# Edge-pass scalar columns moved from the Vector engine to the Scalar engine, and a second PSUM buffer for the per-item sums of the last softmax pass

A Trainium2 kernel in raw Bass, reviewed for correctness before it was run.

## The reference

~~~python
import numpy as np
import jax
import jax.numpy as jnp
def _softmax(x, axis=-1):
    return jax.nn.softmax(x, axis=axis)
def _gelu(x):
    return jax.nn.gelu(x, approximate=True)
def _silu(x):
    return jax.nn.silu(x)
def _sigmoid(x):
    return jax.nn.sigmoid(x)
def _layernorm(x, axis=-1, eps=1e-05):
    m = jnp.mean(x, axis=axis, keepdims=True)
    v = jnp.var(x, axis=axis, keepdims=True)
    return (x - m) / jnp.sqrt(v + eps)
def _scatter_add(tgt, idx, src, axis=0):
    return tgt.at[idx].add(src)
def _segment_sum(src, seg, n):
    return jax.ops.segment_sum(src, seg, n)
kernel_name = 'mk_gnn_preln_d4_gnn_r8_78c9fd'
def setup_inputs(seed: int=0):
    np.random.seed(seed)
    _w = jnp.asarray
    def _rec_inputs():
        import jax
        import jax.numpy as jnp
        _gk = jax.random.key(seed)
        x = -0.000202 + 1 * jax.random.normal(jax.random.fold_in(_gk, 1), (6250, 64), jnp.float32)
        _s = jax.random.randint(jax.random.fold_in(_gk, 2), (100000,), 0, 6250, jnp.int32)
        _d = jax.random.randint(jax.random.fold_in(_gk, 3), (100000,), 0, 6250, jnp.int32)
        _loop = jnp.arange(6250, dtype=jnp.int32)
        src = jnp.concatenate([_s, _d, _loop])
        dst = jnp.concatenate([_d, _s, _loop])
        _o = jnp.argsort(dst, stable=True)
        src = src[_o]
        dst = dst[_o]
        edge_type_16 = jax.random.randint(jax.random.fold_in(_gk, 13), (206250,), 0, 16, jnp.int32)
        edge_type_32 = jax.random.randint(jax.random.fold_in(_gk, 14), (206250,), 0, 32, jnp.int32)
        edge_weight = 9.9816e-05 + 0.999782 * jax.random.normal(jax.random.fold_in(_gk, 15), (206250,), jnp.float32)
        return (x, src, dst, edge_type_16, edge_type_32, edge_weight)
    x, src, dst, edge_type_16, edge_type_32, edge_weight = _rec_inputs()
    def _L0_gnn_setup():
        import jax, jax.numpy as jnp
        import numpy as np
        N_NODES = 12500
        N_EDGES = 156250
        D_FEAT = 64
        def _segment_softmax(vals, idx, num_segments):
            seg_max = jax.ops.segment_max(vals, idx, num_segments=num_segments)
            e = jnp.exp(vals - seg_max[idx])
            seg_sum = jax.ops.segment_sum(e, idx, num_segments=num_segments)
            return e / seg_sum[idx]
        key = jax.random.key(seed)
        k1, k2, k3 = jax.random.split(key, 3)
        x = jax.random.normal(k1, (N_NODES, D_FEAT), dtype=jnp.float32)
        edge_index = jax.random.randint(k2, (2, N_EDGES), 0, N_NODES, dtype=jnp.int32)
        edge_attrs = jax.random.normal(k3, (N_EDGES,), dtype=jnp.float32)
        return {'x': x, 'edge_index': edge_index, 'edge_attrs': edge_attrs}
    _L0_gnn_all = _L0_gnn_setup()
    _L0_gnn_in = {k: v for k, v in _L0_gnn_all.items() if k in ()}
    del _L0_gnn_all
    def _L1_gnn_setup():
        import jax, jax.numpy as jnp
        import numpy as np
        N_NODES = 6250
        N_EDGES = 100000
        D_FEAT = 64
        N_LAYERS = 2
        EPS = 1e-12
        def _agnn_layer(h, src, dst, beta, n_nodes):
            norm = jnp.sqrt(jnp.sum(h * h, axis=-1, keepdims=True))
            nh = h / jnp.maximum(norm, EPS)
            cos = jnp.sum(nh[src] * nh[dst], axis=-1)
            e = beta * cos
            m = jax.ops.segment_max(e, dst, num_segments=n_nodes)
            ee = jnp.exp(e - m[dst])
            den = jax.ops.segment_sum(ee, dst, num_segments=n_nodes)
            p = ee / den[dst]
            out = jax.ops.segment_sum(h[src] * p[:, None], dst, num_segments=n_nodes)
            return jax.nn.relu(out)
        key = jax.random.key(seed)
        k1, k2, k3 = jax.random.split(key, 3)
        x = jax.random.normal(k1, (N_NODES, D_FEAT), dtype=jnp.float32)
        src = jax.random.randint(k2, (N_EDGES,), 0, N_NODES, dtype=jnp.int64)
        dst = jax.random.randint(k3, (N_EDGES,), 0, N_NODES, dtype=jnp.int64)
        beta = jnp.ones((N_LAYERS,), dtype=jnp.float32)
        return {'x': x, 'src': src, 'dst': dst, 'beta': beta}
    _L1_gnn_all = _L1_gnn_setup()
    _L1_gnn_in = {k: v for k, v in _L1_gnn_all.items() if k in ('beta',)}
    del _L1_gnn_all
    def _L2_gnn_setup():
        import jax, jax.numpy as jnp
        import numpy as np
        N_NODES = 12500
        N_EDGES = 125000
        D_IN = 64
        D_OUT = 64
        N_RELS = 16
        key = jax.random.key(seed)
        k1, k2, k3, k4, k5 = jax.random.split(key, 5)
        feat = jax.random.normal(k1, (N_NODES, D_IN), dtype=jnp.float32)
        weight = jax.random.normal(k2, (N_RELS, D_IN, D_OUT), dtype=jnp.float32) * 0.05
        src = jax.random.randint(k3, (N_EDGES,), 0, N_NODES)
        dst = jax.random.randint(k4, (N_EDGES,), 0, N_NODES)
        etypes = jax.random.randint(k5, (N_EDGES,), 0, N_RELS)
        return {'feat': feat, 'weight': weight, 'src': src, 'dst': dst, 'etypes': etypes}
    _L2_gnn_all = _L2_gnn_setup()
    _L2_gnn_in = {k: v for k, v in _L2_gnn_all.items() if k in ('weight',)}
    del _L2_gnn_all
    def _L3_gnn_setup():
        import jax, jax.numpy as jnp
        import numpy as np
        N_NODES = 12500
        N_EDGES = 125000
        IN_F = 64
        OUT_F = 64
        N_REL = 32
        N_BASES = 30
        key = jax.random.key(seed)
        k = jax.random.split(key, 8)
        node_features = jax.random.normal(k[0], (N_NODES, IN_F), dtype=jnp.float32)
        senders = jax.random.randint(k[1], (N_EDGES,), 0, N_NODES, dtype=jnp.int32)
        receivers = jax.random.randint(k[2], (N_EDGES,), 0, N_NODES, dtype=jnp.int32)
        relation_types = jax.random.randint(k[3], (N_EDGES,), 0, N_REL, dtype=jnp.int32)
        basis = jax.random.normal(k[4], (N_BASES, IN_F, OUT_F), dtype=jnp.float32) * 0.01
        coeff = jax.random.normal(k[5], (N_REL, N_BASES), dtype=jnp.float32) * 0.01
        self_weight = jax.random.normal(k[6], (IN_F, OUT_F), dtype=jnp.float32) * 0.01
        bias = jnp.zeros((OUT_F,), dtype=jnp.float32)
        return {'node_features': node_features, 'senders': senders, 'receivers': receivers, 'relation_types': relation_types, 'basis': basis, 'coeff': coeff, 'self_weight': self_weight, 'bias': bias}
    _L3_gnn_all = _L3_gnn_setup()
    _L3_gnn_in = {k: v for k, v in _L3_gnn_all.items() if k in ('basis', 'coeff', 'self_weight', 'bias')}
    del _L3_gnn_all
    return {'x': x, 'src': src, 'dst': dst, 'edge_type_16': edge_type_16, 'edge_type_32': edge_type_32, 'edge_weight': edge_weight, 'L1_gnn_beta': _L1_gnn_in['beta'], 'L2_gnn_weight': _L2_gnn_in['weight'], 'L3_gnn_basis': _L3_gnn_in['basis'], 'L3_gnn_coeff': _L3_gnn_in['coeff'], 'L3_gnn_self_weight': _L3_gnn_in['self_weight'], 'L3_gnn_bias': _L3_gnn_in['bias']}
def reference(x, src, dst, edge_type_16, edge_type_32, edge_weight, L1_gnn_beta, L2_gnn_weight, L3_gnn_basis, L3_gnn_coeff, L3_gnn_self_weight, L3_gnn_bias):
    import jax
    import jax.numpy as jnp
    def _L0_gnn_ref(x, edge_index, edge_attrs):
        import jax, jax.numpy as jnp
        import numpy as np
        N_NODES = 12500
        N_EDGES = 156250
        D_FEAT = 64
        def _segment_softmax(vals, idx, num_segments):
            seg_max = jax.ops.segment_max(vals, idx, num_segments=num_segments)
            e = jnp.exp(vals - seg_max[idx])
            seg_sum = jax.ops.segment_sum(e, idx, num_segments=num_segments)
            return e / seg_sum[idx]
        n = x.shape[0]
        from_, to_ = (edge_index[0], edge_index[1])
        incoming_norm = _segment_softmax(edge_attrs, to_, n)
        outgoing_norm = _segment_softmax(edge_attrs, from_, n)
        norm = jnp.sqrt(incoming_norm * outgoing_norm)
        messages = norm[:, None] * x[from_]
        return jax.ops.segment_sum(messages, to_, num_segments=n)
    def _L1_gnn_ref(x, src, dst, beta):
        import jax, jax.numpy as jnp
        import numpy as np
        N_NODES = 6250
        N_EDGES = 100000
        D_FEAT = 64
        N_LAYERS = 2
        EPS = 1e-12
        def _agnn_layer(h, src, dst, beta, n_nodes):
            norm = jnp.sqrt(jnp.sum(h * h, axis=-1, keepdims=True))
            nh = h / jnp.maximum(norm, EPS)
            cos = jnp.sum(nh[src] * nh[dst], axis=-1)
            e = beta * cos
            m = jax.ops.segment_max(e, dst, num_segments=n_nodes)
            ee = jnp.exp(e - m[dst])
            den = jax.ops.segment_sum(ee, dst, num_segments=n_nodes)
            p = ee / den[dst]
            out = jax.ops.segment_sum(h[src] * p[:, None], dst, num_segments=n_nodes)
            return jax.nn.relu(out)
        n_nodes = x.shape[0]
        h = x
        for i in range(beta.shape[0]):
            h = _agnn_layer(h, src, dst, beta[i], n_nodes)
        return h
    def _L2_gnn_ref(feat, weight, src, dst, etypes):
        import jax, jax.numpy as jnp
        import numpy as np
        N_NODES = 12500
        N_EDGES = 125000
        D_IN = 64
        D_OUT = 64
        N_RELS = 16
        h = feat[src]
        n_rels = weight.shape[0]
        e, d_out = (h.shape[0], weight.shape[2])
        def step(m, rw):
            r, w_r = rw
            mask = jnp.where(etypes == r, 1.0, 0.0).astype(h.dtype)
            m = m + mask[:, None] * (h @ w_r)
            return (m, None)
        m0 = jnp.zeros((e, d_out), dtype=h.dtype)
        m, _ = jax.lax.scan(step, m0, (jnp.arange(n_rels), weight))
        out = jax.ops.segment_sum(m, dst, num_segments=feat.shape[0])
        return out
    def _L3_gnn_ref(node_features, senders, receivers, relation_types, basis, coeff, self_weight, bias):
        import jax, jax.numpy as jnp
        import numpy as np
        N_NODES = 12500
        N_EDGES = 125000
        IN_F = 64
        OUT_F = 64
        N_REL = 32
        N_BASES = 30
        num_nodes = node_features.shape[0]
        n_edges = senders.shape[0]
        rel_weights = jnp.einsum('rb,bio->rio', coeff, basis)
        src_features = node_features[senders]
        seg_ids = receivers * N_REL + relation_types
        agg = jax.ops.segment_sum(src_features, seg_ids, num_segments=num_nodes * N_REL)
        agg = agg.reshape(num_nodes, N_REL, node_features.shape[1])
        aggregated = jnp.einsum('nri,rio->no', agg, rel_weights)
        ones = jnp.ones((n_edges,), dtype=node_features.dtype)
        in_degree = jax.ops.segment_sum(ones, receivers, num_segments=num_nodes)
        in_degree = jnp.maximum(in_degree, 1.0)
        out = aggregated / in_degree[:, None]
        out = out + node_features @ self_weight
        out = out + bias
        return out
    edge_index = jnp.stack([src, dst])
    h = jnp.maximum(_layernorm(x, axis=-1), 0.0)
    x = x + _L0_gnn_ref(h, edge_index, edge_weight)
    h = jnp.maximum(_layernorm(x, axis=-1), 0.0)
    x = x + _L1_gnn_ref(h, src, dst, L1_gnn_beta)
    h = jnp.maximum(_layernorm(x, axis=-1), 0.0)
    x = x + _L2_gnn_ref(h, L2_gnn_weight, src, dst, edge_type_16)
    h = jnp.maximum(_layernorm(x, axis=-1), 0.0)
    x = x + _L3_gnn_ref(h, src, dst, edge_type_32, L3_gnn_basis, L3_gnn_coeff, L3_gnn_self_weight, L3_gnn_bias)
    return x
_drawn_inputs = setup_inputs
def setup_inputs(seed=0):
    import zlib
    import numpy as np
    out = dict(_drawn_inputs(seed))
    spreads = {'L1_gnn_beta': (1.0, 0.6), 'L3_gnn_bias': (0.0, 0.1)}
    factors = {'L3_gnn_basis': 25.092, 'L3_gnn_coeff': 24.135}
    for name, (base, spread) in spreads.items():
        noise = np.random.default_rng([zlib.crc32(name.encode()), seed]).standard_normal(out[name].shape)
        drawn = base * np.exp(spread * noise) if base else spread * noise
        out[name] = jnp.asarray(drawn.astype(out[name].dtype))
    for name, factor in factors.items():
        out[name] = (out[name] * factor).astype(out[name].dtype)
    return out
~~~

## The kernel before

This version passed the check below.

Parts that the change does not touch are left out, as marked.

~~~python
import concourse.bass as bass
from concourse import mybir
from contextlib import ExitStack
F32 = mybir.dt.float32
BF16 = mybir.dt.bfloat16
I32 = mybir.dt.int32
ALU = mybir.AluOpType
ACT = mybir.ActivationFunctionType
AX = mybir.AxisListType.X
P = 128
ITEMS = 6
RING = 6
LONG = 12
PART = 3
CREDIT = 16
D = 64
ROW = D + 1
FIELDS = 6
PER_BANK = 7
BIG = float(2 ** 100)
MARK = float(2 ** 20)
LN_EPS = 1e-5
TURNS = 4
NORM_EPS = 1e-12
RANGE = 40.0
# ... lines 26 to 74 left out
def gnn_program(nc, x, src, dst, type_a, type_b, weight, beta, w_a, basis, coeff, w_self, bias, out):
    pl = Plan(x.shape[0], src.shape[0], w_a.shape[0], coeff.shape[0], basis.shape[0])
    NB, LANES, COLS, NI, NG = pl.blocks, pl.lanes, pl.cols, pl.items, pl.groups
    CH = pl.stage
    FULL = NB - 1
    def scratch(name, shape, dt=F32):
        return nc.dram_tensor(name, shape, dt).ap()
# ... lines 82 to 86 left out
    CHUNK = RING * ITEMS * P
    FULL_TURNS = NI // P
    locals_ = scratch("locals_", ((FULL_TURNS + 1) * P * P,), BF16)
    ctx = ExitStack()
    with ctx:
        def sb(name, shape, dt=F32):
            return ctx.enter_context(nc.sbuf_tensor(name, shape, dt))
        def sem(name):
            return ctx.enter_context(nc.semaphore(name))
        WCOLS = (pl.rel_a + pl.rel_b + 1) * D
        ZW = max(8 * COLS, 2 * NB * D + NB * ROW + (RING + 2) * ITEMS * ROW,
                 2 * NB * D + WCOLS)
        Z = sb("Z", [P, ZW])
        SPAN = (pl.banks - 1) * 512 + PER_BANK * ROW
        pay_d = sb("pay_d", [P, max(COLS * (FIELDS + 1), 2 * SPAN + CHUNK, NB * ROW + 8 * 512)], I32)
        PC = pl.piece
# ... lines 103 to 124 left out
        PADS = max(c for c in range(1, 300) if NI % c == 0)
# ... lines 126 to 159 left out
        SPARE = NB - pl.loops + 1
# ... lines 161 to 167 left out
        WIDE = 512
        CHUNKS = -(-NI // WIDE)
# ... lines 170 to 204 left out
        MOST = max(b - a for a, b in zip([0] + pl.ends, pl.ends)) * 2 * CH
# ... lines 206 to 224 left out
        TURNED = 4
# ... lines 226 to 240 left out
        run_max = sb("run_max", [P, NB])
        out_sum = sb("out_sum", [P, NB])
        col_a = sb("col_a", [P, NB])
        h_parts = sb("h_parts", [P, 4 * D], BF16)
        h_rest = sb("h_rest", [P, D])
        ht = sb("ht", [P, 2 * P], BF16)
        ps = ctx.enter_context(nc.psum_tensor("ps", [P, 8, 512], F32))
        pbig, prow, p_max, p_sum = ps[:, 0:4, :], ps[:, 4:6, :], ps[:, 6, :], ps[:, 7, :]
        p_v = pbig[:, 0:2, :]
        numbers_2, numbers_7 = ps[:, 2, 0:P], ps[:, 7, 0:P]
        dot = ps[:, 2, P:P + 2 * ITEMS].rearrange("p (s j) -> p s j", s=2)
        gmax = ps[:, 2, P + 2 * ITEMS:P + 4 * ITEMS].rearrange("p (s j) -> p s j", s=2)
        p_factor = ps[:, 7, P:P + 3 * ITEMS].rearrange("p (s j) -> p s j", s=3)
        p_exp = ps[:, 6, P:P + 2 * ITEMS].rearrange("p (s j) -> p s j", s=2)
        HALF = ITEMS // 2
        p_row = prow[:, :, 0:ITEMS * D].rearrange("p s (j f) -> p s j f", j=ITEMS)
        p_items = {1: [ps[:, 7, 0:ITEMS * ROW], ps[:, 3, 0:ITEMS * ROW]], 2: [ps[:, 7, 0:ITEMS * ROW]]}
        high_hot = pbig.rearrange("p (s a) c -> p s (a c)", s=2)[:, :, 0:PC * NB].rearrange("p s (c b) -> p s c b", c=PC)
        iota_ps = ps[:, 6, 0:P]
        block_ps = pbig.rearrange("p a c -> p (a c)")
        p_col, p_turn = prow[:, 1, :], {2: ps[:, 3, P:2 * P].bitcast(BF16), 3: ps[:, 6, 0:P].bitcast(BF16)}
        p_self = ps[:, 6, 2 * P:2 * P + D]
        p_part = {2: [ps[:, 3, 2 * P:4 * P]], 3: [ps[:, c, :] for c in range(3)]}
        p_pair = ps[:, 3:6, 0:ITEMS * ROW]
        p_count = block_ps[0:NB, 0:COLS]
        p_rel = ps[0:pl.rel_b, 4, :], ps[0:pl.rel_b, 7, :]
        p_rank = pbig.rearrange("p (s a) c -> p s (a c)", s=2)
        loaded_dst, loaded_src, loaded_w, loaded_types = sem("loaded_dst"), sem("loaded_src"), sem("loaded_w"), sem("loaded_types")
        loaded_basis, loaded_small = sem("loaded_basis"), sem("loaded_small")
# ... lines 270 to 317 left out
        EDGE, AGNN, PLAIN = "edge", "agnn", "plain"
        class Pass:
            def __init__(self, kind, every, gather, column=0, table=None):
                self.p = every
                self.kind, self.column, self.table = kind, column, table
# ... lines 323 to 336 left out
        READ = "read the places of the group's six items"
        def run_pass(eng, steps, table=None, count=NG, ring=RING, blocks=None):
            low, high = min(o for o, _ in steps), max(o for o, _ in steps)
            first = -low
# ... lines 341 to 396 left out
        OPS, ROOTS = (14, 8, 15, 13, 3), (5, 2, 2, 2, 0)
        WIDTH = {2: 256, 3: 512}
        PARTS = {2: pl.rel_a * D // WIDTH[2], 3: pl.rel_b * D // WIDTH[3]}
        HALVES = {2: pl.rel_a * D // 512, 3: pl.rel_b * D // 512}
# ... lines 401 to 412 left out
        FREE = pl.stages // 5
        PACE = COLS // PC // (pl.stages - FREE)
# ... lines 415 to 417 left out
        GUARD_AT = 18
        WIDE_AT = GUARD_AT + 9
        LOCAL_TURNS = -(-(FULL_TURNS + (NI % P > 0)) // 4)
        LOCAL_STORES = 16 * (1 + (NI % P > 0))
        LOADS = [-(-(-(-NG // RING) - s) // 2) for s in range(2)]
        LANE_CUTS = [c for c in ((0, pl.full // 16 * 16), (pl.full // 16 * 16, pl.full)) if c[0] < c[1]]
        EACH = 16 * (len(LANE_CUTS) + (pl.left > 0))
        block = ctx.enter_context(nc.Block())
        @block.sync
        def _(sp):
# ... lines 428 to 431 left out
            for to, given, loaded in ((dst_c, dst, loaded_dst), (wgt_c, weight, loaded_w), (src_c, src, loaded_src),
# ... lines 433 to 436 left out
                if pl.left:
                    sp.dma_start(to[pl.full:P, 0:pl.left], given[whole:].unsqueeze(0)).then_inc(loaded, 16)
                if pl.left and given is weight:
                    sp.dma_start(wgt_c[pl.full:P, pl.left:COLS], weight[0:COLS - pl.left].unsqueeze(0)).then_inc(loaded_w, 16)
# ... lines 441 to 447 left out
            def stage(n, s):
                sp.dma_start(slot_d[0:LANES, s, :, :], payd[:, bass.ds((n * 2 + s) * CH, CH), :]).then_inc(staged[s], 16)
            for part, end in enumerate(pl.ends):
                sp.wait_ge(pay_ready, part + 1)
# ... lines 452 to 477 left out
            for r in range(FULL):
                known = node_of(r).with_bounds(min_val=0, max_val=(NB - 2) * P)
                sp.dma_start(x_sb[:, r, :], x[bass.ds(known, P), :]).then_inc(x_reloaded, 16)
            sp.dma_start(x_sb[0:pl.last, FULL, :], x[FULL * P:, :]).then_inc(x_reloaded, 16)
            def chunk(every, c, s, size):
                sp.wait_ge(pen_made, done(every + (c - 1) * RING - 1))
                sp.dma_start(local_row[:, s, 0:size], locals_[bass.ds(c * CHUNK, size)].unsqueeze(0).to_broadcast([P, size])).then_inc(local_loaded[s], 16)
            def first_chunks(every):
                sp.wait_ge(pen_made, done(every - 1))
                for s in range(2):
                    sp.dma_start(local_row[:, s, :], locals_[s * CHUNK:(s + 1) * CHUNK].unsqueeze(0).to_broadcast([P, CHUNK])).then_inc(local_loaded[s], 16)
            def store_rows(p, r):
                rank = Rank(r, 0, max(r - pl.loops + 1, 0))
                known = node_of(r)
                sp.wait_ge(blk_step(OPS[p]), step_of(p, rank, OPS[p]))
                sp.dma_start(tables[p + 1][bass.ds(known, P), :], tabs[:, rank.spare, :]).then_inc(table_stored, 16)
            def store_halves(p, r):
                rank = Rank(r, 0, max(r - pl.loops + 1, 0))
# ... lines 496 to 521 left out
            for r in range(NB):
                known = node_of(r).with_bounds(min_val=0, max_val=(NB - 2) * P) if r < FULL else None
                sp.wait_ge(blk_step(OPS[4]), step_of(4, Rank(r, 0), OPS[4]))
                if r < FULL:
                    sp.dma_start(out[bass.ds(known, P), :], x_sb[:, r, :]).then_inc(out_stored, 16)
                else:
                    sp.dma_start(out[FULL * P:, :], x_sb[0:pl.last, FULL, :]).then_inc(out_stored, 16)
            sp.wait_ge(out_stored, 16 * NB)
        @block.gpsimd
        def _(pool):
# ... lines 532 to 557 left out
            def gather(ps_):
                used = msg_made if ps_.scaled else summed
                width = ROW if ps_.softmax else D
                def fetch(at):
                    n = ps_.gather + at.g
                    u = at.g + (ps_.gather if ps_.scaled else ps_.every)
                    pool.wait_ge(idx_ready, done(n))
                    pool.wait_ge(used, done(u - RING))
                    pool.sem_inc(gathers_started, 1)
                    for j in range(ITEMS):
                        nc.gpsimd.indirect_dma_start(
                            rows[:, at.slot, j, 0:width], None, ps_.table,
                            bass.IndirectOffsetOnAxis(ap=idx[:, at.slot, j:j + 1], axis=0)).then_inc(gathered[at.slot], 16)
                run_pass(pool, [(0, fetch)])
            for k, ps_ in enumerate([p_edge] + p_agnn):
                pool.wait_ge(table_stored, table_stores(k))
                gather(ps_)
            for k, ps_ in enumerate(p_plain):
                for h in range(HALVES[k + 2]):
                    pool.wait_ge(half_stored[h], 16 * NB * (k + 1 if h < HALVES[2] else 1) + 1)
                gather(ps_)
        @block.scalar
        def _(act):
            act.sem_inc(idx_ready, CREDIT)
            for s in (hot_t_made, hot_32_made, pen_made, fallen, scored_b, keep_made, exp_made, mass_made):
                act.sem_inc(s, CREDIT + NG)
            for s in (part_kept, ht_kept):
                act.sem_inc(s, 1)
            act.wait_ge(less_guard, 1)
            nc.scalar.activation(paydf[:, :, 2], in_w, ACT.Exp)
            nc.scalar.activation(paydf[:, :, 3], tmp_c, ACT.Exp, scale=0.5)
            nc.scalar.activation(out_exp, out_w, ACT.Exp).then_inc(exps_made, 1)
            for k in range(8):
                act.wait_ge(relw_made, k + 1)
                nc.scalar.copy(relw_sb[:, k * 512:(k + 1) * 512], p_rel[k % 2]).then_inc(relw_kept, 1)
            asked = [0]
            def root(col):
# ... lines 595 to 597 left out
            def work(ps_):
                e = ps_.every
                def rows_wanted(at):
                    act.wait_ge(gathered[at.slot], ps_.gathers(at) * (16 * ITEMS))
                    nc.scalar.copy(idx[:, at.slot, :], pdi[:, bass.ds(at.g * ITEMS, ITEMS), ps_.column]).then_inc(idx_ready, 1)
                def penalty(at):
                    act.wait_ge(local_loaded[at.part], 16 * ((ps_.p - 1) * LOADS[at.part] + at.turn + 1))
# ... lines 605 to 616 left out
                def exponentials(at):
                    act.wait_ge(shift_made, done(e + at.g))
                    act.wait_ge(summed, done(e + at.g - 2))
                    nc.scalar.activation(p_exp[:, at.two, :], shifted[:, at.two, :], ACT.Exp).then_inc(exp_made, 1)
                    nc.scalar.activation(msg[:, at.two, :, D], shifted[:, at.two, :], ACT.Exp).then_inc(mass_made, 1)
                def falls(at):
                    act.wait_ge(risen, done(e + at.g))
                    nc.scalar.activation(fall[:, at.two, :], rise[:, at.three, :], ACT.Relu, scale=-1.0).then_inc(fallen, 1)
                def factors(at):
                    act.wait_ge(fallen, done(e + at.g))
                    act.wait_ge(added, done(e + at.g - RING))
                    nc.scalar.activation(keep[:, at.slot, :], fall[:, at.two, :], ACT.Exp, scale=-1.0).then_inc(keep_made, 1)
                def scores_rounded(at):
                    act.wait_ge(spread, done(e + at.g - 2))
                    act.wait_ge(scored, done(e + at.g))
                    nc.scalar.copy(score_b[:, at.two, :], score[:, at.three, :]).then_inc(scored_b, 1)
                p = ps_.p
                def squares(at, from_, to, scale, k):
                    act.wait_ge(blk_root, root_of(p, at, k))
                    nc.scalar.activation(blk_sq, from_, ACT.Square, scale=scale, accum_out=to).then_inc(blk_root, 1)
                    act.wait_ge(blk_root, root_of(p, at, k + 1))
                def sums_root(at):
# ... lines 639 to 652 left out
                def turned_kept(at):
                    act.wait_ge(blk_turned, block_of(p, at) + 1)
                    act.wait_ge(part_made, part_of(p, at, 0))
                    nc.scalar.copy(ht[:, :], p_turn[p]).then_inc(ht_kept, 1)
                def part_copied(c):
                    def one(at):
# ... lines 659 to 661 left out
                            act.wait_ge(half_stored[half], (at.n + (p == 3 and half < HALVES[2]) * NB) * 16 + 1)
                        to = stg[p - 2][spare_of(at)][:, c * WIDTH[p]:(c + 1) * WIDTH[p]]
                        nc.scalar.copy(to, p_part[p][c % len(p_part[p])]).then_inc(part_kept, 1)
                    return one
                def idle(at):
                    pass
                steps, blocks = [], {}
                if ps_.softmax:
                    act.wait_ge(units_made, p)
                    act.wait_ge(local_stored, LOCAL_STORES)
                    steps += [(-2, exponentials), (3, penalty), (0, scores_rounded), (3, narrow_hots), (-1, falls), (-1, factors),
                              (3, wide_hots), (-3, idle)]
                steps += [(RING - 1, rows_wanted), (-2, idle)]
                if p == 0:
                    blocks = {0: [sums_root], 1: [deviation(6, 1)], 2: [length(9, 3)]}
                elif p == 1:
                    blocks = {0: [length(3, 0)]}
                elif p == 2:
                    blocks = {0: [deviation(7, 0)], 1: [turned_kept]}
                    for c in range(PARTS[p]):
                        blocks.setdefault(2 + c * 4 // PARTS[p], []).append(part_copied(c))
                elif p == 3:
                    blocks = {0: [deviation(4, 0)], 1: [turned_kept]}
                    for c in range(PARTS[p]):
                        blocks.setdefault(2 + c * 4 // PARTS[p], []).append(part_copied(c))
                run_pass(act, steps, ring=LONG if ps_.softmax else RING, blocks=blocks)
            act.wait_ge(x_cleared, 1)
# ... lines 689 to 696 left out
                                  given.rearrange("r i o -> i r o")).then_inc(weights_loaded, 16)
                at += rels
            root(col_a[:, :])
            root(col_a[:, :])
            act.wait_ge(table_made, 1)
            act.dma_start(tables[0].rearrange("(b p) f -> p b f", p=P), tab_0).then_inc(table_stored, 16)
            act.wait_ge(bins_loaded_d, 16)
            work(p_edge)
            for ps_ in p_agnn + p_plain:
                work(ps_)
        @block.vector
        def _(dve):
            for s in [factor_kept, hot_f_made, msg_made] + item_added:
                dve.sem_inc(s, CREDIT)
            for s in (multiplied, dotted, scored, group_max, max_made, risen, shift_made):
                dve.sem_inc(s, CREDIT + NG)
            steps = [0]
            def link(ins):
                steps[0] += 1
                ins.then_inc(dve_step, 1)
                dve.wait_ge(dve_step, steps[0])
            def linked(t, per, k):
                return steps[0] + t * per + k
            asked = [0]
            def ask(ins):
# ... lines 722 to 725 left out
            if pl.left:
# ... lines 727 to 729 left out
                v.memset(typ_b[:, pl.left:COLS], 0)
            v.engine_nop().then_inc(tails_made, 1)
            dve.wait_ge(iota_made, 2)
            v.tensor_scalar(ident[:, :], iota[:, 0:P], lane[:, 0:1], None, ALU.is_equal)
# ... lines 734 to 753 left out
            link(v.tensor_scalar(bin_rows[64:P, :], iota[64:P, 0:NB], lane_64[64:P, 0:1], None, ALU.is_equal))
            v.engine_nop().then_inc(consts_made, 1)
            dve.wait_ge(loaded_dst, EACH)
            link(v.tensor_scalar(tmp_i, dst_c, 7, None, ALU.arith_shift_right))
            link(v.tensor_copy(bin_c, tmp_i))
            def hot_col(turn, b, cut):
                dve.wait_ge(hot_col_used, turn - TURNED + CREDIT + 1)
                v.tensor_scalar(hot_cols[turn % TURNED][:, cut], bin_c[:, cut], float(b), None, ALU.is_equal).then_inc(hot_col_made, 1)
            def hot_columns(start, end):
# ... lines 763 to 776 left out
            link(v.tensor_scalar(wide[:, :], spread_of[:, 2:3], RANGE, None, ALU.is_gt))
            v.engine_nop().then_inc(wide_made, 1)
            hot_columns(GUARD_AT, GUARD_AT + 4)
            dve.wait_ge(guard_spread, 1)
# ... lines 781 to 787 left out
            with dve.If(is_wide == 1):
                dve.wait_ge(hot_col_used, WIDE_AT + CREDIT)
                dve.wait_ge(loaded_src, EACH)
                for k, (keys, less) in enumerate(((src_c, out_w), (dst_c, in_w))):
# ... lines 792 to 795 left out
                    with dve.Fori(0, NB) as b:
                        turn = k * NB + b
                        with dve.Fori(0, P) as n:
# ... lines 799 to 804 left out
                            dve.wait_ge(numbered, i + 1)
                            v.reduce_max(cand[:, bass.ds(n, 1)], tmp_c, AX).then_inc(reduced, 1)
                            dve.wait_ge(reduced, i + 1)
                        v.engine_nop().then_inc(cand_made, 1)
                        dve.wait_ge(cand_turned, turn + 1)
                        v.reduce_max(block_max[:, :], p_max[:, 0:P], AX).then_inc(block_max_made, 1)
# ... lines 811 to 815 left out
                        with dve.Fori(0, P) as n:
# ... lines 817 to 823 left out
                            dve.wait_ge(lessened, i + 1)
                v.engine_nop().then_inc(wide_set, 1)
            link(v.tensor_tensor(tmp_c, out_w, in_w, ALU.add))
            v.engine_nop().then_inc(less_guard, 1)
            hot_columns(WIDE_AT, NB)
            dve.wait_ge(hot_col_used, NB + CREDIT)
            dve.wait_ge(exps_made, 1)
            link(v.tensor_tensor_scan(earlier, p_count, tmp_c[0:NB, :], 0.0, ALU.add, ALU.bypass))
# ... lines 832 to 845 left out
            for part, (start, end) in enumerate(zip([0] + pl.ends, pl.ends)):
                cut = slice(start * 2 * CH, end * 2 * CH)
                n = cut.stop - cut.start
                if part:
                    dve.wait_ge(hot_col_used, NB + part * NB + CREDIT)
                v.memset(pos_c[:, cut], 0.0)
                link(v.tensor_scalar(earlier[:, cut], earlier[:, cut], bin_start[:, 0:1], None, ALU.add))
# ... lines 853 to 857 left out
                def take_ranks(b):
                    turn = part * NB + b
                    dve.wait_ge(hot_col_used, NB + turn + CREDIT + 1)
                    if turn:
                        dve.wait_ge(ranks_taken, turn)
# ... lines 863 to 878 left out
                link(v.scalar_tensor_tensor(out=payd[:, cut, FIELDS], in0=lane_i[:, cut], scalar=float(NI), in1=tmp_i[:, cut],
                                            op0=ALU.mult, op1=ALU.add))
                v.engine_nop().then_inc(pay_ready, 1)
            link(v.tensor_copy(bin_rank[:, :], p_col[0:NB, 1:2]))
            v.tensor_scalar(rank_hot[:, :], iota[0:NB, 0:NB], bin_rank[:, 0:1], None, ALU.is_equal)
# ... lines 884 to 905 left out
            link(v.tensor_scalar(fresh[:, 1:NI], fresh[:, 1:NI], -BIG, None, ALU.mult))
            v.engine_nop().then_inc(blocks_ready, 1)
            link(v.tensor_scalar(tmp_i, src_c, 7, None, ALU.arith_shift_right))
            link(v.tensor_copy(high_c, tmp_i))
# ... lines 910 to 950 left out
            def work(ps_):
                e = ps_.every
                link(v.tensor_copy(numbers_2 if ps_.softmax else numbers_7, iota[:, 0:P]))
                def items(a, at):
                    return a[:, bass.ds(at.g * ITEMS, ITEMS)]
                def one_hots(at):
                    nodes = items(ps_.local, at).unsqueeze(2).to_broadcast([P, ITEMS, P])
                    every = (numbers_2 if ps_.softmax else numbers_7).unsqueeze(1).to_broadcast([P, ITEMS, P])
                    if ps_.softmax:
                        dve.wait_ge(summed, done(e + at.g - 2))
                        v.tensor_tensor(hot_f[:, at.two, :, :], every, nodes, ALU.is_equal).then_inc(hot_f_made, 1)
                    else:
                        dve.wait_ge(summed, done(e + at.g - 3))
                        v.tensor_tensor(hot_d[:, at.three, :, :], every, nodes, ALU.is_equal).then_inc(hot_f_made, 1)
                    if ps_.kind == EDGE:
                        v.tensor_copy(p_factor[:, at.three, :], items(pdf[:, :, 3], at)).then_inc(factor_kept, 1)
                def multiply(at):
                    dve.wait_ge(gathered[at.slot], (ps_.gathers(at) + 1) * (16 * ITEMS))
                    dve.wait_ge(dst_rows, done(e + at.g))
                    v.tensor_tensor(prod[:, at.two, :, :], rows[:, at.slot, :, 0:D], p_row[:, at.two, :, :],
                                    ALU.mult).then_inc(multiplied, 1)
                def dot_products(at):
                    dve.wait_ge(multiplied, done(e + at.g))
                    v.reduce_sum(dot[:, at.two, :], prod[:, at.two, :, :], AX).then_inc(dotted, 1)
                def scores(at):
                    dve.wait_ge(dotted, done(e + at.g))
                    v.tensor_tensor(score[:, at.three, :], dot[:, at.two, :], rows[:, at.slot, :, D], ALU.mult).then_inc(scored, 1)
                def group_maxima(at):
                    dve.wait_ge(spread, done(e + at.g))
# ... lines 980 to 999 left out
                def less_maxima(at):
                    dve.wait_ge(edge_max, done(e + at.g))
                    v.tensor_tensor(shifted[:, at.two, :], score[:, at.three, :], p_max[:, 0:ITEMS], ALU.subtract).then_inc(shift_made, 1)
                def messages(at):
                    if ps_.softmax:
                        dve.wait_ge(exp_made, done(e + at.g))
                        to, factor = msg[:, at.two, :, :], p_exp[:, at.two, :]
                    else:
                        dve.wait_ge(gathered[at.slot], (ps_.gathers(at) + 1) * (16 * ITEMS))
                        dve.wait_ge(summed, done(e + at.g - 3))
                        to, factor = msg_d[:, at.three, :, :], p_factor[:, at.three, :]
                        dve.wait_ge(factor_kept, done(at.g))
                        v.tensor_copy(to[:, :, D], items(pdf[:, :, 2], at))
                    v.tensor_tensor(to[:, :, 0:D], rows[:, at.slot, :, 0:D],
                                    factor.unsqueeze(2).to_broadcast([P, ITEMS, D]), ALU.mult).then_inc(msg_made, 1)
                def sum_of(j):
                    def one_sum(at):
                        if j == 0:
                            dve.wait_ge(summed, done(e + at.g))
                            dve.wait_ge(keep_made, done(e + at.g))
                            dve.wait_ge(added, done(e + at.g - 1))
                        else:
                            dve.wait_ge(item_added[j - 1], done(e + at.g))
                        of_block = acc[:, bass.ds(place_at(at, j), ROW)]
                        v.scalar_tensor_tensor(out=of_block, in0=of_block, scalar=keep[:, at.slot, j:j + 1],
                                               in1=p_items[p][at.slot % len(p_items[p])][:, j * ROW:(j + 1) * ROW], op0=ALU.mult,
                                               op1=ALU.add).then_inc(item_added[j], 1)
                    return one_sum
                p = ps_.p
                x_flat = Z[:, 0:NB * D]
                def x_of(rank):
                    return x_flat[:, bass.ds(rank.n * D, D)]
                def whole(rank):
                    known = nc.values_load_multi_w_load_instructions(
                        place_of_rank[0:1, bass.ds(rank.n, 1)], engines=[dve.engine], min_val=0, max_val=(pl.banks - 1) * 512 + PER_BANK * ROW,
                        skip_runtime_bounds_check_because="places of ranks")[1][0]
                    rank.place = known.with_bounds(min_val=0, max_val=(pl.banks - 1) * 512 + (PER_BANK - 1) * ROW)
                    dve.wait_ge(added, done(e + rank.last))
                    return acc[:, bass.ds(rank.place, D)], acc[:, bass.ds(rank.place + D, 1)]
                def cleared(rank, k):
# ... lines 1040 to 1048 left out
                def row_free(rank):
                    dve.wait_ge(table_stored, (rank.n * 16 if not rank.spare else 0) + table_stores(p))
                def with_factor(rank, k, column):
                    then(rank, k, v.tensor_scalar(blk_c[:, 3:4], blk_c[:, 3:4], NORM_EPS, None, ALU.max))
# ... lines 1053 to 1080 left out
                def edge_table(rank):
# ... lines 1082 to 1085 left out
                    unit_row(rank, 14)
                def agnn_mean(rank, to):
                    sums, mass = whole(rank)
                    then(rank, 1, v.tensor_scalar(blk_c[:, 0:1], mass, 1e-30, None, ALU.max))
# ... lines 1090 to 1135 left out
                def direct_sum(j):
                    def one_sum(at):
                        if j == 0:
                            dve.wait_ge(summed, done(e + at.g))
                            dve.wait_ge(added, done(e + at.g - 1))
                        else:
                            dve.wait_ge(item_added[j - 1], done(e + at.g))
                        of_block = acc[:, bass.ds(place_at(at, j), ROW)]
                        v.scalar_tensor_tensor(out=of_block, in0=of_block, scalar=1.0, in1=p_pair[:, at.three, j * ROW:(j + 1) * ROW],
                                               op0=ALU.mult, op1=ALU.add).then_inc(item_added[j], 1)
                    return one_sum
                direct = [(-2, direct_sum(j)) for j in range(ITEMS)]
                if ps_.kind == PLAIN:
                    run_pass(dve, [(1, one_hots), (-2, READ)] + direct, places, blocks=blocks)
                elif ps_.kind == EDGE:
                    dve.wait_ge(table_made, 1)
                    dve.wait_ge(table_stored, 16)
                    run_pass(dve, [(1, one_hots), (-2, READ), (0, messages)] + direct, places, blocks=blocks)
                else:
# ... lines 1155 to 1163 left out
            link(v.tensor_copy(w_parts[D:P, 2, :], w_parts[D:P, 0, :]))
            v.engine_nop().then_inc(weights_split, 1)
            dve.wait_ge(x_loaded, 16 * (1 + (FULL < NB)))
            layer_norm()
# ... lines 1168 to 1171 left out
            dve.wait_ge(bins_loaded_d, 16)
            for b in range(LOCAL_TURNS):
                dve.wait_ge(local_turned, b + 1)
                whole = min(4, FULL_TURNS - 4 * b)
                last = v.tensor_copy(local_t[:, 4 * b:4 * b + whole, :], p_sum[:, 0:whole * P].rearrange("p (c l) -> p c l", l=P)) if whole else None
                if NI % P and whole < 4:
                    last = v.tensor_copy(local_t[0:NI % P, FULL_TURNS, :], p_sum[0:NI % P, whole * P:(whole + 1) * P])
                last.then_inc(local_kept, 1)
            dve.wait_ge(local_kept, LOCAL_TURNS)
            dve.wait_ge(loaded_small, 32)
            dve.wait_ge(x_reloaded, 16 * NB)
            link(v.memset(acc[:, :], 0.0))
            work(p_edge)
            v.engine_nop().then_inc(units_made, 1)
            clear_run()
            work(p_agnn[0])
            v.engine_nop().then_inc(units_made, 1)
            clear_run()
            work(p_agnn[1])
            for h in range(HALVES[2]):
                dve.wait_ge(half_stored[h], 16 * NB + 1)
            v.memset(rows[:, :, :, D], 1.0).then_inc(ones_set, 1)
            for ps_ in p_plain:
                work(ps_)
        @block.tensor
        def _(pe):
# ... lines 1198 to 1219 left out
            pe.wait_ge(wide_made, 1)
            mm(p_max[:, 2 * P:2 * P + 1], ones[0:1, :], spread_of[0:1, 0:1], start=True, stop=True).then_inc(guard_spread, 1)
            is_wide = nc.values_load_multi_w_load_instructions(
                wide[0:1, 0:1], engines=[pe.engine], min_val=0, max_val=1,
                skip_runtime_bounds_check_because="the result of a comparison")[1][0]
            counts(GUARD_AT + 1, WIDE_AT)
            with pe.If(is_wide == 1):
                with pe.Fori(0, 2 * NB) as b:
                    pe.wait_ge(cand_made, b + 1)
                    mm(p_max[:, 0:P], cand[:, :], ident[:, :], start=True, stop=True).then_inc(cand_turned, 1)
                    pe.wait_ge(block_max_made, b + 1)
                    mm(p_max[:, 0:P], block_max[:, 0:1].to_broadcast([P, P]), ident[:, :],
                       start=True, stop=True).then_inc(node_max_spread, 1)
            counts(WIDE_AT, NB)
            pe.wait_ge(keys_made, 1)
            mm(p_col[0:NB, P:P + NB], bin_key[:, 0:1].to_broadcast([NB, NB]), ident[0:NB, 0:NB], start=True, stop=True).then_inc(keys_spread, 1)
            pe.wait_ge(items_made, 1)
            mm(p_col[0:NB, 1:2], precedes[:, :], ones[0:NB, 0:1], start=True, stop=True)
            mm(p_col[0:NB, 0:1], precedes[:, :], bin_items[:, :], start=True, stop=True).then_inc(first_col_made, 1)
            for part, (start, end) in enumerate(zip([0] + pl.ends, pl.ends)):
                pe.wait_ge(from_made, part + 1)
# ... lines 1241 to 1268 left out
            pe.sem_inc(piece_used, TURNS)
            mm(iota_ps, ones[0:1, :], iota[0:1, 0:P], start=True, stop=True).then_inc(iota_spread, 1)
            mm(p_sum[:, 0:3 * NB], zeros[0:1, :], iota[0:1, 0:3 * NB], start=True, stop=False)
            def sum_piece(at):
# ... lines 1273 to 1277 left out
            run_pass(pe, [(0, sum_piece)], count=COLS // PC, ring=TURNS)
            mm(p_sum[:, 0:3 * NB], zeros[0:1, :], iota[0:1, 0:3 * NB], start=False, stop=True).then_inc(out_summed, 1)
            def work(ps_):
                e = ps_.every
# ... lines 1282 to 1297 left out
                                      score_b[:, at.two, a * HALF + j:a * HALF + j + 1].to_broadcast([P, P]),
                                      ident_b[:, :], start=False, stop=j == HALF - 1)
                    last.then_inc(spread, 1)
                def maxima_of_edges(at):
                    pe.wait_ge(hot_t_made, done(e + at.g))
                    pe.wait_ge(shift_made, done(e + at.g - 1))
                    pe.wait_ge(max_made, done(e + at.g))
                    for j in range(ITEMS):
                        k = at.slot * ITEMS + j
                        last = mm(p_max[:, j:j + 1], hot_t[:, at.slot, j, :], run[:, k:k + 1], start=True, stop=True)
                    last.then_inc(edge_max, 1)
                def sums_per_item(at):
                    pe.wait_ge(added, done(e + at.g - len(p_items[p])))
                    pe.wait_ge(hot_f_made, done(e + at.g))
                    pe.wait_ge(msg_made, done(ps_.gather + at.g))
                    pe.wait_ge(mass_made, done(e + at.g))
                    for j in range(ITEMS):
                        last = mm(p_items[p][at.slot % len(p_items[p])][:, j * ROW:(j + 1) * ROW], hot_f[:, at.two, j, :], msg[:, at.two, j, :],
                                  start=True, stop=True)
                    last.then_inc(summed, 1)
                def sums_per_node(at):
                    pe.wait_ge(added, done(e + at.g - 3))
                    pe.wait_ge(hot_f_made, done(e + at.g))
                    if ps_.scaled:
                        pe.wait_ge(msg_made, done(ps_.gather + at.g))
                    else:
                        pe.wait_ge(gathered[at.slot], (ps_.gathers(at) + 1) * (16 * ITEMS))
                    for j in range(ITEMS):
                        given = msg_d[:, at.three, j, :] if ps_.scaled else rows[:, at.slot, j, :]
                        last = mm(p_pair[:, at.three, j * ROW:(j + 1) * ROW], hot_d[:, at.three, j, :], given, start=True, stop=True)
                    last.then_inc(summed, 1)
                p = ps_.p
                def turn_block(rank):
# ... lines 1331 to 1336 left out
                    last.then_inc(blk_turned, 1)
                def product(to, col, n):
                    for part, q in enumerate((0, 0, 1)):
                        last = mm(to, ht[:, q * P:(q + 1) * P], w_parts[:, part, col:col + n],
# ... lines 1341 to 1347 left out
                def part_product(c):
                    n = len(p_part[p])
                    ago = n if c >= n else c + PARTS[p] - max(q for q in range(PARTS[p]) if q % n == c)
                    def one(rank):
                        pe.wait_ge(ht_kept, block_of(p, rank) + 1)
                        pe.wait_ge(part_kept, part_of(p, rank, c + 1 - ago))
                        product(p_part[p][c % len(p_part[p])], (p == 3) * pl.rel_a * D + c * WIDTH[p], WIDTH[p]).then_inc(part_made, 1)
                    return one
                blocks = {}
# ... lines 1357 to 1386 left out
def kernel(x, src, dst, edge_type_16, edge_type_32, edge_weight, L1_gnn_beta, L2_gnn_weight,
# ... lines 1388 to 1396 left out
    for name, a in given.items():
        a = np.ascontiguousarray(a)
        arrays[f"in_{name}"] = a
        args.append(nc.dram_tensor(f"in_{name}", a.shape, mybir.dt.from_np(a.dtype), kind="ExternalInput").ap())
    out = nc.dram_tensor("out", np.shape(x), F32, kind="ExternalOutput").ap()
# ... lines 1402 to 1405 left out
~~~

## The change

The change takes load off the Vector engine and lets TensorE run further ahead of it. In the edge pass, ScalarE now copies the exponent column into `msg_d` and the factor into `p_factor`, one group ahead, with `p_factor` spread over banks 0 to 2 so that each of its three slots has its own bank. In the second attention pass, the per-item sums alternate between bank 7 and a second set of six slices in the free columns of banks 2 and 6. TensorE then waits only for the additions of two groups back, as it already did in the first attention pass.

~~~diff
--- before.py
+++ after.py
@@ -249,13 +249,17 @@
         p_v = pbig[:, 0:2, :]
         numbers_2, numbers_7 = ps[:, 2, 0:P], ps[:, 7, 0:P]
         dot = ps[:, 2, P:P + 2 * ITEMS].rearrange("p (s j) -> p s j", s=2)
         gmax = ps[:, 2, P + 2 * ITEMS:P + 4 * ITEMS].rearrange("p (s j) -> p s j", s=2)
-        p_factor = ps[:, 7, P:P + 3 * ITEMS].rearrange("p (s j) -> p s j", s=3)
+        p_factor = pbig[:, 0:3, 0:ITEMS]
         p_exp = ps[:, 6, P:P + 2 * ITEMS].rearrange("p (s j) -> p s j", s=2)
         HALF = ITEMS // 2
         p_row = prow[:, :, 0:ITEMS * D].rearrange("p s (j f) -> p s j f", j=ITEMS)
-        p_items = {1: [ps[:, 7, 0:ITEMS * ROW], ps[:, 3, 0:ITEMS * ROW]], 2: [ps[:, 7, 0:ITEMS * ROW]]}
+        bank_3 = [ps[:, 3, j * ROW:(j + 1) * ROW] for j in range(ITEMS)]
+        bank_7 = [ps[:, 7, j * ROW:(j + 1) * ROW] for j in range(ITEMS)]
+        bank_2 = [ps[:, 2, P + 4 * ITEMS + j * ROW:P + 4 * ITEMS + (j + 1) * ROW] for j in range(ITEMS - 1)]
+        bank_6 = [ps[:, 6, 2 * P + D:2 * P + D + ROW]]
+        p_items = {1: [bank_7, bank_3], 2: [bank_7, bank_2 + bank_6]}
         high_hot = pbig.rearrange("p (s a) c -> p s (a c)", s=2)[:, :, 0:PC * NB].rearrange("p s (c b) -> p s c b", c=PC)
         iota_ps = ps[:, 6, 0:P]
         block_ps = pbig.rearrange("p a c -> p (a c)")
         p_col, p_turn = prow[:, 1, :], {2: ps[:, 3, P:2 * P].bitcast(BF16), 3: ps[:, 6, 0:P].bitcast(BF16)}
@@ -577,9 +581,10 @@
                     pool.wait_ge(half_stored[h], 16 * NB * (k + 1 if h < HALVES[2] else 1) + 1)
                 gather(ps_)
         @block.scalar
         def _(act):
-            act.sem_inc(idx_ready, CREDIT)
+            for s in (idx_ready, factor_kept):
+                act.sem_inc(s, CREDIT)
             for s in (hot_t_made, hot_32_made, pen_made, fallen, scored_b, keep_made, exp_made, mass_made):
                 act.sem_inc(s, CREDIT + NG)
             for s in (part_kept, ht_kept):
                 act.sem_inc(s, 1)
@@ -670,10 +675,17 @@
                     act.wait_ge(units_made, p)
                     act.wait_ge(local_stored, LOCAL_STORES)
                     steps += [(-2, exponentials), (3, penalty), (0, scores_rounded), (3, narrow_hots), (-1, falls), (-1, factors),
                               (3, wide_hots), (-3, idle)]
+                def edge_values(at):
+                    act.wait_ge(summed, done(at.g - 3))
+                    nc.scalar.copy(msg_d[:, at.three, :, D], pdf[:, bass.ds(at.g * ITEMS, ITEMS), 2])
+                    nc.scalar.copy(p_factor[:, at.three, :], pdf[:, bass.ds(at.g * ITEMS, ITEMS), 3]).then_inc(factor_kept, 1)
                 steps += [(RING - 1, rows_wanted), (-2, idle)]
                 if p == 0:
+                    act.wait_ge(sums_cleared, 1)
+                    act.wait_ge(table_stored, 16)
+                    steps += [(1, edge_values)]
                     blocks = {0: [sums_root], 1: [deviation(6, 1)], 2: [length(9, 3)]}
                 elif p == 1:
                     blocks = {0: [length(3, 0)]}
                 elif p == 2:
@@ -705,9 +717,9 @@
             for ps_ in p_agnn + p_plain:
                 work(ps_)
         @block.vector
         def _(dve):
-            for s in [factor_kept, hot_f_made, msg_made] + item_added:
+            for s in [hot_f_made, msg_made] + item_added:
                 dve.sem_inc(s, CREDIT)
             for s in (multiplied, dotted, scored, group_max, max_made, risen, shift_made):
                 dve.sem_inc(s, CREDIT + NG)
             steps = [0]
@@ -961,10 +973,8 @@
                         v.tensor_tensor(hot_f[:, at.two, :, :], every, nodes, ALU.is_equal).then_inc(hot_f_made, 1)
                     else:
                         dve.wait_ge(summed, done(e + at.g - 3))
                         v.tensor_tensor(hot_d[:, at.three, :, :], every, nodes, ALU.is_equal).then_inc(hot_f_made, 1)
-                    if ps_.kind == EDGE:
-                        v.tensor_copy(p_factor[:, at.three, :], items(pdf[:, :, 3], at)).then_inc(factor_kept, 1)
                 def multiply(at):
                     dve.wait_ge(gathered[at.slot], (ps_.gathers(at) + 1) * (16 * ITEMS))
                     dve.wait_ge(dst_rows, done(e + at.g))
                     v.tensor_tensor(prod[:, at.two, :, :], rows[:, at.slot, :, 0:D], p_row[:, at.two, :, :],
@@ -1008,9 +1018,8 @@
                         dve.wait_ge(gathered[at.slot], (ps_.gathers(at) + 1) * (16 * ITEMS))
                         dve.wait_ge(summed, done(e + at.g - 3))
                         to, factor = msg_d[:, at.three, :, :], p_factor[:, at.three, :]
                         dve.wait_ge(factor_kept, done(at.g))
-                        v.tensor_copy(to[:, :, D], items(pdf[:, :, 2], at))
                     v.tensor_tensor(to[:, :, 0:D], rows[:, at.slot, :, 0:D],
                                     factor.unsqueeze(2).to_broadcast([P, ITEMS, D]), ALU.mult).then_inc(msg_made, 1)
                 def sum_of(j):
                     def one_sum(at):
@@ -1021,9 +1030,9 @@
                         else:
                             dve.wait_ge(item_added[j - 1], done(e + at.g))
                         of_block = acc[:, bass.ds(place_at(at, j), ROW)]
                         v.scalar_tensor_tensor(out=of_block, in0=of_block, scalar=keep[:, at.slot, j:j + 1],
-                                               in1=p_items[p][at.slot % len(p_items[p])][:, j * ROW:(j + 1) * ROW], op0=ALU.mult,
+                                               in1=p_items[p][at.slot % 2][j], op0=ALU.mult,
                                                op1=ALU.add).then_inc(item_added[j], 1)
                     return one_sum
                 p = ps_.p
                 x_flat = Z[:, 0:NB * D]
@@ -1180,8 +1189,9 @@
             dve.wait_ge(local_kept, LOCAL_TURNS)
             dve.wait_ge(loaded_small, 32)
             dve.wait_ge(x_reloaded, 16 * NB)
             link(v.memset(acc[:, :], 0.0))
+            v.engine_nop().then_inc(sums_cleared, 1)
             work(p_edge)
             v.engine_nop().then_inc(units_made, 1)
             clear_run()
             work(p_agnn[0])
@@ -1306,14 +1316,14 @@
                         k = at.slot * ITEMS + j
                         last = mm(p_max[:, j:j + 1], hot_t[:, at.slot, j, :], run[:, k:k + 1], start=True, stop=True)
                     last.then_inc(edge_max, 1)
                 def sums_per_item(at):
-                    pe.wait_ge(added, done(e + at.g - len(p_items[p])))
+                    pe.wait_ge(added, done(e + at.g - 2))
                     pe.wait_ge(hot_f_made, done(e + at.g))
                     pe.wait_ge(msg_made, done(ps_.gather + at.g))
                     pe.wait_ge(mass_made, done(e + at.g))
                     for j in range(ITEMS):
-                        last = mm(p_items[p][at.slot % len(p_items[p])][:, j * ROW:(j + 1) * ROW], hot_f[:, at.two, j, :], msg[:, at.two, j, :],
+                        last = mm(p_items[p][at.slot % 2][j], hot_f[:, at.two, j, :], msg[:, at.two, j, :],
                                   start=True, stop=True)
                     last.then_inc(summed, 1)
                 def sums_per_node(at):
                     pe.wait_ge(added, done(e + at.g - 3))
~~~

## The check

The check is the build for the chip, then a run in the instruction-level simulator with its race detector on. The run must end, and the outputs must be finite and agree with the reference within bounds. The ways it can end:

A. it passes
B. a data race: two accesses to the same memory (SBUF, PSUM or DRAM) that nothing orders, a PSUM bank conflict among them
C. a semaphore race: a wait that different increments can meet, or an increment or clear that is not ordered with a wait and can change what the wait sees
D. deadlock or hang: instructions wait on each other for ever, whether the build finds the cycle, the simulator stops, or the run times out
E. NaN or inf turns up in an output or on the way
F. wrong values: finite, but they differ from the reference by more than the check allows
G. a read of memory that was never written or still holds another tile's data, or an access out of bounds
H. the build refuses the kernel: no space, an operand or instruction that the hardware rules do not allow, or a check of the builder such as low-precision accumulation
I. the chip stops the program with an error

## The review, before the run

**Edge pass, `p_factor` and column D of `msg_d`.** ScalarE writes both in `edge_values`. VectorE reads the factor after `dve.wait_ge(factor_kept, done(at.g))`, and TensorE reads column D after `msg_made`.
- RAW: `factor_kept` sits on the second ScalarE copy, so it covers the first. The older code relied on the same pattern with `exps_made`. TensorE is ordered transitively through VectorE.
- WAR: `act.wait_ge(summed, done(at.g - 3))` matches the three slots. `summed` of g-3 implies `msg_made` of g-3, so the factor was read and the messages consumed.
- Banks: group g uses bank g % 3, while `numbers_7` stays in bank 7 and `p_pair` in banks 3 to 5. ScalarE and VectorE do not meet in a bank.
- Bytes: ScalarE writes column D and VectorE writes 0:D, as `msg` already did.

**Counts.** `factor_kept` gets its `CREDIT` and one increment per group, now all from ScalarE. The credit was removed from the VectorE list, so nothing is doubled.

**Start of the pass.** ScalarE waits for `sums_cleared` and `table_stored` before touching `msg_d` or banks 0 to 2. VectorE increments `sums_cleared` after its set-up, and the waits visible before it need nothing from ScalarE's pass. The declaration of `sums_cleared` is not visible. The diff adds none, so it must already exist in the omitted semaphore list. An earlier increment there would weaken the wait.

**Deadlock.** ScalarE at turn t waits for `summed` of t-2. VectorE's `messages(t)` needs the factor produced at turn t-1. No cycle appears.

**Second attention pass, addresses.** Bank 2 holds `numbers_2` 0:128, `dot` 128:140 and `gmax` 140:152. The new slices occupy 152:477. In bank 6, `p_max` uses 0:6, `p_exp` 128:140 and `p_self` 256:320; the new slice is 320:385. Nothing overlaps and everything fits in 512 columns. `at.slot % 2` agrees on both engines because the rings are even. `added` of g-2 is the right reuse distance. All matmuls into banks 2 and 6 in this pass are `start=True, stop=True`, so accumulation bits do not matter.

**Second attention pass, banks.** This is the least trusted place. The Trainium skill page "PSUM — Partial Sum Buffer" says two engines on one bank and quadrant collide even at disjoint columns, so ordering must be by bank.
- Bank 2 was used only by VectorE in the code shown for this pass: `one_hots` reads `numbers_2`, `dot_products` writes `dot`, `scores` reads it, and `gmax` also lives there. TensorE now writes five slices there for odd groups.
- `sums_per_item(g)` waits for `added` g-2, `hot_f_made`, `msg_made` and `mass_made`. None of these holds VectorE back after `messages(g)`. By these waits alone, VectorE can run the next `one_hots`, whose wait is only `summed` of its own g-2, or the next `dot_products`, while TensorE writes bank 2.
- Bank 6 receives `p_max` from TensorE, `p_exp` from ScalarE, and now item 5. `maxima_of_edges` waits for `hot_t_made`, `shift_made` and `max_made`, none of which says VectorE has finished reading item 5 of an odd group. Previously sum reads were confined to bank 7 or bank 3.
- `exponentials(g+1)`, which writes `p_exp` in bank 6, waits for `summed` of g-1 and `shift_made` of g+1; whether these order it with item 5 of group g depends on the step lists.

Program order could still close these gaps. `sum_of(5)` would have to precede the maximum update, and TensorE would have to run the sums before the next `spread`. The VectorE and TensorE step lists are not shown. However, double buffering pays only if TensorE starts the sums before VectorE finishes the previous group's additions. That overlap is what exposes bank 6. No new wait was added for it.

**Numerics.** The copies carry the same values, and the sums are only relocated.

A 0.36, B 0.49, C 0.02, D 0.04, E 0.01, F 0.02, G 0.01, H 0.04, I 0.01

Forecast: B

## The result

The version failed with a data race.

~~~text
PsumBankConflict: PSUM bank conflict (core 0): DVE READ(ps) and the earlier PE WRITE(ps) both use PSUM bank 6, partitions 0-31, and nothing orders them: the earlier instruction is PE instruction #11552 and engine DVE is only synchronized with PE instructions through #11534. Two engines may not access one 2048-byte PSUM bank within the same 32-partition quadrant at the same time, reads included and whether or not their bytes overlap (here partitions 0-127 on PE and 0-127 on DVE): the bank is one single-ported RAM per partition and the hardware does not arbitrate. On trn2 the NEFF runs to completion and NRT reports TRAINIUM_NC_ERROR_TYPE_PSUM_COLLISION (NRT_EXEC_COMPLETED_WITH_ERR, code 1004), a colliding read can return corrupted data and a colliding Activation or DVE write is mostly dropped; measured for every pairing of a PE write, an Activation read or write and a DVE read or write in one block, clean across quadrants and across banks. Order the two with a semaphore wait, or put them on different banks. (neuron-cc's scheduler fences such pairs, in a pass concourse does not run; Tile serializes the accesses to each PSUM bank.)
Prior Instruction I-29871 :  PE Matmult out=[dt.float32@ps_set+3077:[[4096, 128], [1, 1]]] in=[dt.bfloat16@run_set+23:[[36, 128], [1, 1]], dt.bfloat16@hot_t_set+2944:[[4608, 128], [1, 128]]] start_tensor_calc=True stop_tensor_calc=True tile_size=(128, 128) tile_position=(0, 0)  update:S[edge_max]++1
Current Instruction I-16621 : DVE TensorScalarPtr out=[dt.float32@pay_d_set:R[DVE_tmp_16619][[11662, 128], [1, 65]]] in=[dt.float32@pay_d_set:R[DVE_tmp_16619][[11662, 128], [1, 65]], dt.float32@keep_set+11:[[36, 128], [1, 1]], dt.float32@ps_set+3392:[[4096, 128], [1, 65]]] op0=AluOpType.mult reverse0=False op1=AluOpType.add reverse1=False apply_transpose=False is_tensor_scalar_addr=False is_scalar_tensor_tensor=True is_tensor_tensor_scan=False negate_second_output=False  update:S[item_added5]++1
~~~

## Why

**The two instructions.** The PSUM tensor is `[P, 8, 512]`, so bank 6 starts at element 3072.
- The PE write is at 3077, which is bank 6, column 5. It updates `edge_max`, so it is the last matmul of `maxima_of_edges`, writing `p_max[:, 5:6]`. Its `run_set+23` is 3·6+5, so it is slot 3, item 5.
- The DVE read is at 3392 = 3072+320, and 320 is `2 * P + D`. That is the single slice of `bank_6`, which only `p_items[2]` uses. Its `keep_set+11` is 1·6+5, so it is `sum_of(5)` for slot 1 in pass 2.

**The order.** Call the slot-1 group g. Slot 3 is not a group before g. Messages of g need `exp_made`, hence `shift_made`, hence `edge_max` of g. So PE had issued those maxima before `summed` of g, for which `sum_of(0)` waits. The nearest later group in slot 3 is g+2.

`maxima_of_edges` of g+2 waits for `hot_t_made`, `shift_made` of g+1 and `max_made` of g+2. DVE's step list is left out, but the message shows that none of these follows DVE's read of item 5 of g. On the other side, `sum_of(5)` waits only for `item_added[4]`, DVE's own semaphore, and `sum_of(0)` waits for `summed` of g. DVE's wait for `edge_max` of g+2 is in `less_maxima`. So the write and the read are unordered, as the message says: DVE knows PE only through #11534, and the write is #11552.

**The lines at fault.** The cause is `bank_6 = [ps[:, 6, 2 * P + D:2 * P + D + ROW]]` together with `2: [bank_7, bank_2 + bank_6]`. The columns are disjoint from the six of `p_max` that `maxima_of_edges` writes, but the bank is the same. Before the change, pass 2 read its sums from bank 7 only, so running `p_max` ahead was harmless.

The message does not involve `edge_values`, the three-bank `p_factor`, `sums_cleared` or the moved `factor_kept` credit. They serve the edge pass, which runs before pass 2, and the detector stopped nothing there.

**Repair (not run).** No repair is shown. The smallest supported one returns pass 2 to its single buffer: `2: [bank_7, bank_7]`, and in `sums_per_item` a wait for `added` of g-1 when `p` is 2, keeping g-2 for pass 1. This restores the banks and the wait with which the earlier version passed, so it cures this conflict rather than hiding it. It gives up the second buffer.

Making `maxima_of_edges` also wait for `added` of g-2 would order the reported pair. It would not show that PE's writes of item 5 are ordered with `p_exp`, with DVE's `p_max` reads, or with DVE's use of bank 2. Moving item 5 to the free columns of bank 7 would make odd and even groups share that bank under a g-2 wait.

**Not settled.** The report names one pair. Whether bank 2, or ScalarE in bank 6, also conflicts is not shown. The softmax step lists of VectorE and TensorE are left out, so the exact distance between the two steps rests on the slots. Output values were not compared.

## On a chip

It would do harm on a chip whenever the two accesses overlap in time: the skill page on PSUM says the hardware neither arbitrates nor stalls, the run ends with status 1004, and colliding reads mostly return wrong data. Here the wrong data would be added into `acc`. How often they overlap in this kernel is not shown.

## The review in hindsight

The forecast was right, and the review named the reported pair: "`maxima_of_edges` waits for `hot_t_made`, `shift_made` and `max_made`, none of which says VectorE has finished reading item 5 of an odd group." The deciding step was to check ordering by bank after finding that the columns did not overlap.

It worked through bank 2 first, and the run does not say whether bank 2 conflicts. It left open whether "Program order could still close these gaps", fairly, since the VectorE and TensorE step lists are left out. The run settles that for bank 6: PE wrote the maxima of slot 3 before DVE had read item 5 of slot 1.

## What to carry to other kernels

When a PSUM buffer is moved into the spare columns of another bank, list every engine that touches that bank in the same phase, because column overlap is not the test: two engines collide on one bank and quadrant whatever the bytes. For each pair, find a wait that orders the accesses in both directions. Waits that protect the buffer's own reuse, such as `added` of g-2 here, need not order accesses by the bank's other tenants. A slice that spills into a second bank needs the check again for that bank.
